# A change to a kernel

A Trainium2 kernel in raw Bass. Each change is traced through the code before it is run; then its result is given, and at the end why.

## The kernel

This version passes the check below. Parts that the changes do not touch are left out, as marked.

~~~python
from contextlib import ExitStack
import numpy as np
import concourse.bass as bass
from concourse import mybir
F32 = mybir.dt.float32
BF16 = mybir.dt.bfloat16
I32 = mybir.dt.int32
ALU = mybir.AluOpType
ACT = mybir.ActivationFunctionType
AX = mybir.AxisListType
P = 128
SEQ = 64
TILES = 16
HEADS, HD = 16, 64
PAIRS = HEADS // 2
DEPTH = 6
# ... lines 17 to 23 left out
def build(nc, a, out):
    ctx = ExitStack()
    with ctx:
# ... lines 27 to 32 left out
        def sem(name, first=0):
# ... lines 34 to 39 left out
        k.ident = sb("ident", [P, P])
# ... lines 41 to 60 left out
        k.oT = sb("oT", [P, PAIRS, 2, P])
# ... lines 62 to 65 left out
        k.w1 = pb("w1", [P, 1024])
        k.w2 = pb("w2", [P, 1024])
        k.pt = pb("pt", [P, 512])
        k.py = pb("py", [P, 512])
# ... lines 70 to 75 left out
        k.a_to0 = sb("a_to0", [P, PAIRS])
# ... lines 77 to 126 left out
        k.m_proj = sb("m_proj", [P, 9, 4, P])
# ... lines 128 to 148 left out
        k.end = Names()
        k.end.xs = k.xs[:, 1, :, :]
        k.end.xnT = k.kT[:, :, :, :].rearrange("p a h n -> p (a h n)")[:, 0:512]
        k.end.gate = k.qT[:, :, :, :].rearrange("p a h n -> p (a h n)")[:, 0:1536].rearrange("p (c n) -> p c n", c=3)
        k.end.hid = k.v2[:, :, :, :].rearrange("p a b n -> p (a b n)")[:, 0:1536].rearrange("p (c n) -> p c n", c=3)
        k.end.turn, k.end.gates, k.end.lines = k.w2[:, 512:1024], k.w0[:, 0:512], k.w0[:, 512:1024]
# ... lines 155 to 162 left out
        k.m3_bcol = sb("m3_bcol", [P, 8])
        k.m_gated = k.gate[:, 0, :]
        k.m_gateB = k.b_wqkv[:, :].rearrange("p (g n) -> p g n", n=512)
        k.m_xT = k.qT[:, :, :, :].rearrange("p a h n -> p (a h n)").rearrange("p (q n) -> p q n", q=4)
        k.m_projT, k.m_sq, k.m_accT = (k.kT[:, :, :, :].rearrange("p a h n -> p (a h n)")[:, 512 * i:512 * i + 512]
                                       for i in range(3))
# ... lines 169 to 172 left out
        k.m_hid = [b[:, :, :, :].rearrange("p a h n -> p (a h n)").rearrange("p (c n) -> p c n", c=4)
                   for b in (k.turned, k.straights[1])]
# ... lines 175 to 180 left out
        k.stored = sem("stored")
# ... lines 182 to 201 left out
        k.o_psum = sem("o_psum", PHANTOM)
        k.oT_ready = sem("oT_ready", PHANTOM)
        k.y_psum = sem("y_psum", PHANTOM)
# ... lines 205 to 279 left out
        k.d.o_psum = sem("small_o_psum", PHANTOM)
        k.d.rows = sem("small_rows", PHANTOM)
        k.d.o_turned = sem("small_o_turned", PHANTOM)
        k.d.oT_ready = sem("small_oT_ready", PHANTOM)
        k.d.y_psum = sem("small_y_psum", PHANTOM)
# ... lines 285 to 300 left out
        k.ring_read = sem("ring_read")
        k.applied = sem("gate_applied")
        k.out_done = sem("experts_out")
        k.acc_summed = sem("acc_summed")
        k.acc_turned = sem("acc_turned")
        k.acc_added = sem("acc_added")
# ... lines 307 to 310 left out
        k.gb_loaded = [sem(f"gate_spread{i}") for i in range(SPREAD)]
# ... lines 312 to 327 left out
        def _(act):
            for s, first in primed[1::2]:
                act.sem_inc(s, first)
# ... lines 331 to 377 left out
def softmax_sum_vector(dve, k, T, s):
    for heads, ready in zip(HALVES, (k.low_exp, k.exp_ready)):
        dve.wait_ge(ready, T + 1)
        last = dve.tensor_reduce(k.den[:, s, heads], k.prob[:, s, heads, :], AX.X, ALU.add)
    last.then_inc(k.den_ready, 1)
# ... lines 383 to 386 left out
def softmax_scale_gpsimd(pool, k, T, s):
    pool.wait_ge(k.rden_ready, T + 1)
    flat = k.prob[:, s, :, :]
    pool.tensor_tensor(flat, flat, k.rden[:, s, :, None].broadcast_to([P, HEADS, SEQ]),
                       ALU.mult).then_inc(k.prob_ready, 1)
def stats_vector(dve, k, n, T, s, rows):
    dve.bn_stats(n.stats[:, s, :], rows).then_inc(n.stat, 1)
# ... lines 394 to 399 left out
def rstd_gpsimd(pool, k, n, T, s):
    pool.wait_ge(n.mv, T + 1)
    pool.tensor_tensor(n.roots[:, s, :], n.means[:, s, 1:2], k.eps[:, 0:1], ALU.add).then_inc(n.eps, 1)
# ... lines 403 to 405 left out
FIRST = PHANTOM + TILES
QUADS = TILES // 4
# ... lines 408 to 412 left out
LAST = ALL_QUADS - 1
# ... lines 414 to 416 left out
def is_cross(g):
    return -TILES <= g < 0
# ... lines 419 to 442 left out
def layers_tensor(pe, k):
    def turn_x(g):
# ... lines 445 to 453 left out
        pe.transpose(k.pt[:, 0:P], k.normed[:, g % 2, :], k.ident[:, :]).then_inc(k.xT_psum, 1)
# ... lines 455 to 475 left out
    def cross_values(g):
# ... lines 477 to 480 left out
        pe.wait_ge(k.oT_ready, T - 1)
# ... lines 482 to 495 left out
    def cross_rows(g):
# ... lines 497 to 499 left out
        pe.wait_ge(k.oT_ready, T + 1)
# ... lines 501 to 503 left out
        mm.then_inc(k.y_psum, 1)
# ... lines 505 to 529 left out
    def values(g):
        T, t, d = FIRST + g, g % TILES, g // TILES
        pe.wait_ge(k.bv_loaded, 16 * (d + 1))
        pe.wait_ge(k.oT_ready, T - 1)
# ... lines 534 to 546 left out
    def rows(p, g):
        d = p // (TILES // 2)
        pe.wait_ge(k.oT_ready, FIRST + 2 * p + 2)
# ... lines 550 to 556 left out
    def rows_end(p):
        row_heads(p, range(PAIRS - AFTER, PAIRS)).then_inc(k.row_psum, 1)
# ... lines 559 to 594 left out
    def scores(g):
# ... lines 596 to 598 left out
        for p in range(2):
            r = slice(64 * p, 64 * p + 64)
            for b in range(2):
                pe.matmul(k.w1[64 * b:64 * b + 64, 512 * p:512 * p + 512], k.ident16[r, r],
                          k.band16[r, None, :].broadcast_to([SEQ, PAIRS, SEQ]), start=True, stop=False,
                          skip_group_check=True)
# ... lines 605 to 612 left out
    def quad_in(Q):
# ... lines 614 to 616 left out
        else:
            pe.wait_ge(k.z_ready, QUADS)
# ... lines 619 to 626 left out
    def hidden(Q, c, g):
        at, n = CHUNKS[c]
        if c == 0:
            pe.wait_ge(k.xn_ready, Q + 1)
            pe.wait_ge(k.c_loaded, 48 * (Q // QUADS + 1))
# ... lines 632 to 664 left out
    def end_in():
        pe.wait_ge(k.row_added, STEPS // 2)
        pe.wait_ge(k.oT_ready, FIRST + STEPS)
# ... lines 668 to 675 left out
    def end_hidden(Q, c):
# ... lines 677 to 690 left out
        pe.matmul(k.end.lines[0:n, :], k.c_w1[:, at:at + n], xnT[:, :], start=True, stop=True).then_inc(k.line_psum, 1)
# ... lines 692 to 697 left out
    def end_of_layers():
# ... lines 699 to 704 left out
        attend_tensor(pe, k, (STEPS - 1) % 2, k.w2).then_inc(k.o_psum, 1)
# ... lines 706 to 731 left out
    for g in range(-TILES, STEPS + 1):
        this, before, before2 = stages_of(g)
# ... lines 734 to 786 left out
        if before2:
            pe.wait_ge(k.pT_ready, FIRST + g - 1)
            attend_tensor(pe, k, g % 2, k.w2).then_inc(k.o_psum, 1)
# ... lines 790 to 793 left out
def layers_scalar(act, k):
    def copy_in(q):
        act.wait_ge(k.z_psum, q + 1)
        both = k.pt[:, :].rearrange("p (b n) -> p b n", n=SEQ)
# ... lines 798 to 800 left out
    def quad_normalise(Q):
        act.wait_ge(k.quad_rstd, 3 * Q + 3)
        for j in range(4):
            last = act.activation(k.end.xs[:, j, :] if Q == LAST else k.xs[:, 0, j, :],
                                  (k.end.turn if Q == LAST else k.pt)[:, j * P:(j + 1) * P], ACT.Identity,
                                  bias=k.below4[:, j:j + 1], scale=k.rstd4[:, j:j + 1])
        last.then_inc(k.quad_norm, 1)
    def affine(Q):
        act.wait_ge(k.quad_cols, Q + 1)
        act.wait_ge(k.c_loaded, 48 * (Q // QUADS + 1))
        act.activation(quad_buffers(k, Q).xnT[:, :], (k.end.turn if Q == LAST else k.pt[:, :]), ACT.Identity, bias=k.c_cols[:, 1:2],
                       scale=k.c_cols[:, 0:1]).then_inc(k.xn_ready, 1)
    def gelu(Q, c):
        n = CHUNKS[c][1]
        act.wait_ge(k.gate_psum, 3 * Q + c + 1)
        act.activation(quad_buffers(k, Q).gate[0:n, c, :], (k.end.gates if Q >= LAST - 1 else k.pt)[0:n, :], ACT.Gelu, bias=k.c_cols[0:n, 5 + c:6 + c]).then_inc(k.gated, 1)
    def unshift(q):
        act.wait_ge(k.z_fed, ALL_QUADS - QUADS + q + 1)
        act.wait_ge(k.k_added, FIRST + STEPS)
        act.copy(k.zout[64:P, 8 * q:8 * q + 8, SEQ - 1], k.zlast[64:P, 8 * q:8 * q + 8])
        act.copy(k.zout[64:P, 8 * q:8 * q + 8, 0:SEQ - 1], k.z[64:P, 8 * q:8 * q + 8, 1:SEQ]).then_inc(k.unshifted, 1)
    def turned_x(g):
        act.wait_ge(k.xT_psum, FIRST + g + 1)
        act.copy(k.xT[:, g % 2, :], k.pt[:, 0:P]).then_inc(k.xT_ready, 1)
    def turned_probs(g):
        act.wait_ge(k.pT_psum, FIRST + g + 1)
        act.copy(k.probT[:, :, :], k.w2[:, :]).then_inc(k.pT_ready, 1)
    def outputs(g):
        act.wait_ge(k.o_psum, FIRST + g + 1)
        act.wait_ge(k.row_psum, pairs_before(g + 3))
        act.copy(k.oT[:, :, g % 2, :], k.w2[:, :].rearrange("p (h n) -> p h n", n=P)).then_inc(k.oT_ready, 1)
    def end_of_layers():
        g = STEPS - 1
        quad_normalise(LAST - 1)
        exp_scalar(act, k, FIRST + g, g % 2, 8.0)
# ... lines 836 to 858 left out
    for g in range(-TILES, STEPS + 1):
        T, s = FIRST + g, g % 2
        this, before, before2 = stages_of(g)
        hid = quad_at(g, HIDDEN)
        if before2:
            exp_scalar(act, k, T - 2, s, 0.125 if is_cross(g - 2) else 8.0)
        if this and not is_cross(g):
# ... lines 866 to 875 left out
        if this and not is_cross(g):
            act.wait_ge(k.k_psum, T + 1)
            act.wait_ge(k.k_norm2, T)
            act.activation(k.sq[:, 1, :, :], k.w1[:, :], ACT.Square).then_inc(k.k_squared, 1)
        if hid is not None:
            gelu(hid, 0)
        if before:
            act.wait_ge(k.v_psum, T)
            act.copy(k.v2[:, 1 - s, :, :], k.w2[:, :]).then_inc(k.v_ready, 1)
        if g == -TILES:
            turned_x(g + 1)
        if is_cross(g):
            act.wait_ge(k.k_psum, T + 1)
            act.copy(k.kT[:, s, :, :], k.w1[:, :]).then_inc(k.kT_ready, 1)
        if is_cross(g + 1) and g > -TILES:
# ... lines 891 to 898 left out
        if before and g >= 1:
            act.wait_ge(k.kT_psum, T)
            act.copy(k.kT[:, 1 - s, :, :], k.w1[:, :]).then_inc(k.kT_ready, 1)
        if hid is not None:
            gelu(hid, 2)
            if this:
                act.preload_act_table_set("natural_log_exp_and_others")
        if this and not is_cross(g):
            act.wait_ge(k.newton_step, T * NEWTON + 1)
            act.activation(k.lognorm[:, :, :], k.norm2[:, :, :], ACT.Ln).then_inc(k.logged, 1)
            act.wait_ge(k.logged, T + 1)
            act.activation(k.rnorms[:, s, :, :], k.lognorm[:, :, :], ACT.Exp, scale=-0.5).then_inc(k.seeded, 1)
        if before2 and not is_cross(g - 2):
            outputs(g - 2)
    end_of_layers()
    return in_slot
def layers_vector(dve, k):
    def cross_stats(g):
        if g == 2 - TILES:
            dve.wait_ge(k.x_next, 16)
# ... lines 919 to 925 left out
    def query_bias(g):
# ... lines 927 to 929 left out
        dve.tensor_tensor(k.qT[:, g % 2, :, :], k.w0[:, :].rearrange("p (h n) -> p h n", n=P),
                          k.a_lo[:, :, None].broadcast_to([P, PAIRS, P]), ALU.add).then_inc(k.qT_ready, 1)
    def cross_mask(g):
# ... lines 933 to 937 left out
        dve.tensor_tensor(logits.rearrange("p h a m -> p a h m"),
                          k.w1[:, :].rearrange("p (a h m) -> p a h m", a=2, m=SEQ),
                          k.a_mask[:, None, None, :].broadcast_to([P, 2, PAIRS, SEQ]), ALU.add).then_inc(k.masked, 1)
# ... lines 941 to 943 left out
    def cross_update(g):
        T, x = FIRST + g, k.x[:, g + TILES, :]
        dve.wait_ge(k.y_psum, T + 1)
        dve.wait_ge(k.to1_added, T + 1)
        dve.tensor_tensor(x, x, k.py[:, 0:P], ALU.add).then_inc(k.updated, 1)
# ... lines 949 to 953 left out
    def output_bias(g):
        if g == -TILES:
            dve.wait_ge(k.ty_loaded, 32)
        dve.wait_ge(k.o_psum, FIRST + g + 1)
        dve.tensor_tensor(k.oT[:, :, g % 2, :], k.w2[:, :].rearrange("p (h n) -> p h n", n=P),
                          k.a_to0[:, :, None].broadcast_to([P, PAIRS, P]), ALU.add).then_inc(k.oT_ready, 1)
    def rotations(d):
        dve.wait_ge(k.bq_loaded, 32 * (d + 1))
        dve.tensor_tensor(k.rot[:, :, :].rearrange("p a d -> p (a d)"), k.rope[:, :], k.b_scales[:, :],
                          ALU.mult).then_inc(k.rot_ready, 1)
        dve.wait_ge(k.rot_ready, d + 1)
    def rotate(g, i, w, turned, squared, transposed, added):
# ... lines 966 to 972 left out
        half = HD // 2
        for to, of in ((slice(0, half), slice(half, HD)), (slice(half, HD), slice(0, half))):
            last = dve.tensor_tensor(k.turned[:, i, :, to], heads[:, :, of],
                                     rot[:, 2 * i + 1, None, to].broadcast_to([P, HEADS, half]), ALU.mult)
        last.then_inc(turned, 1)
    def square_norms(g):
        T = FIRST + g
        for i, norm2 in enumerate((k.q_norm2, k.k_norm2)):
            dve.tensor_reduce(k.norm2[:, i, :], k.sq[:, i, :, :], AX.X, ALU.add).then_inc(norm2, 1)
# ... lines 982 to 984 left out
    def refine_norms(g):
# ... lines 986 to 988 left out
        dve.tensor_tensor(u, r, r, ALU.mult).then_inc(k.newton_step, 1)
        dve.wait_ge(k.newton_step, T * NEWTON + 2)
        dve.scalar_tensor_tensor(out=u, in0=u, scalar=-0.5, in1=m, op0=ALU.mult,
                                 op1=ALU.mult).then_inc(k.newton_step, 1)
        dve.wait_ge(k.newton_step, T * NEWTON + 3)
        dve.scalar_tensor_tensor(out=r, in0=u, scalar=1.5, in1=r, op0=ALU.add,
                                 op1=ALU.mult).then_inc(k.newton_step, 1)
    def feed(bank, first, n):
        cols = bank[:, 0:n * SEQ].rearrange("p (b n) -> p b n", n=SEQ)
        low, high = k.z[0:64, first:first + n, :], k.z[64:P, first:first + n, 1:SEQ]
        dve.tensor_tensor(low, low, cols[0:64], ALU.add)
        end = k.zlast[64:P, first:first + n]
        dve.tensor_tensor(end, end, cols[64:P, :, SEQ - 1], ALU.add)
        return dve.tensor_tensor(high, high, cols[64:P, :, 0:SEQ - 1], ALU.add)
    def quad_stats(Q):
        dve.wait_ge(k.quad_rows, Q + 1)
        dve.wait_ge(k.quad_rstd, 3 * Q)
        for j in range(4):
            last = dve.bn_stats(k.stats4[:, j, :], (k.end.turn if Q == LAST else k.pt)[:, j * P:(j + 1) * P])
        last.then_inc(k.quad_stat, 1)
        dve.wait_ge(k.quad_stat, Q + 1)
        for j in range(4):
            last = dve.bn_aggr(k.mv4[:, j, :], k.stats4[:, j, :])
        last.then_inc(k.quad_mv, 1)
    def gate(Q, c):
# ... lines 1014 to 1016 left out
        dve.scalar_tensor_tensor(out=quad_buffers(k, Q).hid[0:n, c, :], scalar=k.c_cols[0:n, 2 + c:3 + c],
                                 in0=(k.end.lines if Q >= LAST - 1 else k.py)[0:n, :], in1=quad_buffers(k, Q).gate[0:n, c, :], op0=ALU.add, op1=ALU.mult).then_inc(k.hid_ready, 1)
    def add_back(q):
        dve.wait_ge(k.back_psum, q + 1)
        for i, bank in enumerate(back_banks(k, q)):
            rows = k.x[:, 4 * q:4 * q + 4, 64 * i:64 * i + 64]
            last = dve.tensor_tensor(rows, rows, bank.rearrange("p (j n) -> p j n", n=64), ALU.add)
        last.then_inc(k.back_added, 1)
# ... lines 1025 to 1035 left out
    def end_of_layers():
# ... lines 1037 to 1044 left out
        dve.wait_ge(k.o_psum, FIRST + STEPS)
# ... lines 1046 to 1068 left out
    for g in range(-TILES, STEPS + 1):
        T, s = FIRST + g, g % 2
        this, before, before2 = stages_of(g)
# ... lines 1072 to 1088 left out
        if is_cross(g + 2):
            cross_normalise(g + 2)
        if is_cross(g - 4):
# ... lines 1092 to 1098 left out
        if local:
            rotate(g, 1, k.w1, k.k_turned, k.k_squared, k.kT_psum, k.k_added)
# ... lines 1101 to 1116 left out
        if is_cross(g - 3):
# ... lines 1118 to 1120 left out
            dve.tensor_copy(k.band16[:, :], k.band[:, :])
            quantise_largest(dve, k)
        if g == QUANTISE + 2:
            quantise_weights(dve, k)
        if g == QUANTISE + 4:
            fp8_weight_vector(dve, k)
        if is_cross(g - 1):
            cross_mask(g - 1)
        if is_cross(g - 2):
            output_bias(g - 2)
    end_of_layers()
    return in_slot
def layers_gpsimd(pool, k):
    def norm(g, i, added, final):
        T, s = FIRST + g, g % 2
        pool.wait_ge(added, T + 1)
        pool.tensor_tensor(k.straights[s][:, i, :, :], k.straights[s][:, i, :, :],
                           k.rnorms[:, s, i, :, None].broadcast_to([P, HEADS, HD]), ALU.mult).then_inc(final, 1)
    def add(g, i, turned, added):
        T, s = FIRST + g, g % 2
        pool.wait_ge(turned, T + 1)
        pool.tensor_tensor(k.straights[s][:, i, :, :], k.straights[s][:, i, :, :], k.turned[:, i, :, :],
                           ALU.add).then_inc(added, 1)
    def quad_rstd(Q):
# ... lines 1145 to 1147 left out
        pool.tensor_tensor(r, k.mv4[:, 0:4, 1], k.eps[:, 0:4], ALU.add).then_inc(k.quad_eps, 1)
# ... lines 1149 to 1152 left out
        pool.tensor_tensor(b, k.mv4[:, 0:4, 0], r, ALU.mult).then_inc(k.quad_rstd, 1)
        pool.wait_ge(k.quad_rstd, 3 * Q + 2)
        pool.tensor_tensor(b, k.zero4[:, :], b, ALU.subtract).then_inc(k.quad_rstd, 1)
    def add_to1(g):
# ... lines 1157 to 1160 left out
        pool.tensor_tensor(x, x, k.a_to1[:, :], ALU.add).then_inc(k.to1_added, 1)
# ... lines 1162 to 1165 left out
        this, before, before2 = stages_of(g)
# ... lines 1167 to 1187 left out
def layers_sync(sp, k, a):
    for d in range(1, DEPTH):
# ... lines 1190 to 1199 left out
        sp.wait_ge(k.hid_ready, 3 * d * QUADS)
        sp.dma_start(k.c_w1[:, :], a["c_w1"][d]).then_inc(k.c_loaded, 16)
        sp.dma_start(k.c_cols[:, :], a["c_cols"][d]).then_inc(k.c_loaded, 16)
        sp.wait_ge(k.out_psum, d * QUADS)
# ... lines 1204 to 1208 left out
def quantise_spread(dve, k):
# ... lines 1210 to 1212 left out
    dve.tensor_scalar(k.wdiag[:, :], k.ident[0:4, 0:4], k.wmaxT[:, 0:1], None, ALU.mult).then_inc(q.diag, 1)
def quantise_step(dve, k):
    q = k.quant
    dve.wait_ge(q.spread, 1)
    dve.tensor_scalar(k.wstep[:, :], k.pt[:, P:P + 4], 1.0 / 127.0, None, ALU.mult).then_inc(q.step, 1)
    dve.wait_ge(q.step, 1)
def quantise_weights(dve, k):
# ... lines 1220 to 1225 left out
    dve.tensor_tensor(w, w, wide(k.wstep), ALU.mult).then_inc(q.done, 1)
def quantise_tensor(pe, k, n):
    if n == 0:
        pe.wait_ge(k.quant.wmax, 1)
        pe.transpose(k.pt[0:4, 0:P], k.wmax[:, :], k.ident[:, :]).then_inc(k.quant.turned, 1)
# ... lines 1231 to 1233 left out
def fp8_weight_vector(dve, k):
# ... lines 1235 to 1242 left out
    dve.scalar_tensor_tensor(out=k.f_w[:, :], in0=k.f_low[:, :], scalar=1.0, in1=k.f_val[:, :],
                             op0=ALU.add, op1=ALU.mult).then_inc(k.f.weight, 1)
LEAD = 16
END_SLOTS = 2
NE = (9, 8)
ORDER = ([8, 0, 1, 2, 3, 4, 5, 6, 7], [0, 1, 2, 3, 4, 5, 6, 7])
JOBS = QUADS * (NE[0] + NE[1])
SLOTS = LEAD + JOBS + 2
SPREAD = 6
# ... lines 1252 to 1263 left out
def job_at(u):
    J = u - LEAD
    if not 0 <= J < JOBS:
        return None
    e = int(J >= QUADS * NE[0])
    q, i = divmod(J - e * QUADS * NE[0], NE[e])
    return e, q, ORDER[e][i], i, J
def block(e, q):
    return LEAD + (QUADS * NE[0] + NE[1] * q if e else NE[0] * q)
BLOCKS = [(e, q) for e in range(2) for q in range(QUADS)]
# ... lines 1274 to 1279 left out
TAIL_AT = {block(e, q) + NE[e] + 1: (e, q) for e, q in BLOCKS}
SIM_AT = 45
def ring_uses():
    uses = []
    for u in range(SLOTS):
        job = [("hidden", job_at(u)[4], c) for c in range(4)] if job_at(u) else []
# ... lines 1286 to 1302 left out
    for r, (u, use) in enumerate(uses):
        bank = 2
# ... lines 1305 to 1309 left out
USES = ring_uses()
RING = {use: r for use, (r, bank, prior) in USES.items()}
def ring(k, use):
    return (k.w0[:, 0:512], k.w0[:, 512:1024], k.w2[:, 512:1024])[USES[use][1]]
def on_w0(W):
    return W % 2 == 1 and END_SLOTS < W < LEAD - 3
def logits_bank(k, W):
    return k.w0 if on_w0(W) else k.w1
def earlier_in_bank(W):
    return max((w for w in range(W) if on_w0(w) == on_w0(W)), default=None)
def gated_before(J):
    return sum(job_at(LEAD + j)[2] < 8 for j in range(J))
def merged_tensor(pe, k, layers_in_slot):
    d = k.d
    acc = k.w2[:, 0:512]
    claimed = []
    def claim(use):
        r, bank, prior = USES[use]
        claimed.append(r)
        if prior is not None:
            pe.wait_ge(k.ring_read, prior + 1)
        elif bank < 2:
            pe.wait_ge(d.pT_ready, PHANTOM + max(W for W in range(len(WORKS)) if on_w0(W)) + 1)
        return ring(k, use)
    def hidden(job, c):
        e, q, x, i, J = job
        if c == 0:
            pe.wait_ge(k.ring_read, RING["turn", e, q] + 1)
# ... lines 1338 to 1341 left out
        pe.matmul(claim(("hidden", J, c)), k.m_fc[:, x, c * P:(c + 1) * P], k.m_xT[:, q, :],
                  start=True, stop=True).then_inc(k.ring_full, 1)
    def output(job, c):
        e, q, x, i, J = job
        if c == 0 and i == 0:
            pe.wait_ge(k.acc_added, e * QUADS + q)
        if c == 0 and J:
            pe.wait_ge(k.applied, J)
        pe.wait_ge(k.ring_read, RING["hidden", J, c] + 1)
        mm = pe.matmul(acc, k.m_proj[:, x, c, :], k.m_hid[J % 2][:, c, :], start=(c == 0), stop=(c == 3))
        if c == 3:
            mm.then_inc(k.out_done, 1)
    def tail(e, q):
        pe.wait_ge(k.acc_summed, e * QUADS + q + 1)
        for j in range(4):
            mm = pe.transpose(acc[:, j * P:(j + 1) * P], k.m_accT[:, j * P:(j + 1) * P], k.ident[:, :])
        mm.then_inc(k.acc_turned, 1)
    def turn_quad(e, q):
        pe.wait_ge(k.fresh.normed, PHANTOM + TILES + NUMBER[e + 1, 4 * q + 3] + 1)
        w = claim(("turn", e, q))
        for j in range(4):
            mm = pe.transpose(w[:, j * P:(j + 1) * P], k.y[:, 4 * q + j, :], k.ident[:, :])
        mm.then_inc(k.ring_full, 1)
    def raw(q):
        pe.wait_ge(k.ring_read, RING["turn", 1, q] + 1)
        pe.matmul(claim(("raw", 1, q)), k.m_wp[:, :], k.m_xT[:, q, :], start=True, stop=True).then_inc(k.ring_full, 1)
    def logits(e, q):
        w = claim(("logits", e, q))
        pe.wait_ge(k.ring_read, RING["raw" if e else "turn", e, q] + 1)
        if e:
            pe.wait_ge(k.ring_read, RING["sim", 1, 0] + 1)
# ... lines 1373 to 1379 left out
    def gates(e, q):
        pe.wait_ge(k.gate_ready, e * QUADS + q + 1)
        w = claim(("gates", e, q))
        for j in range(4):
            mm = pe.transpose(w[0:NE[e], j * P:(j + 1) * P], k.m_gate[:, 4 * q + j, 0:NE[e]], k.ident[:, :])
        mm.then_inc(k.ring_full, 1)
    def sim():
        pe.wait_ge(k.sim_scaled, 1)
        pe.transpose(claim(("sim", 1, 0))[:, 0:8], k.m_sim[:, :], k.ident[0:8, 0:8]).then_inc(k.ring_full, 1)
    def front_rows(u):
        return (k.w2[:, 0:144], k.w2[:, 256:384]) if u < LEAD else (k.py[:, 2 * P:2 * P + 144], k.pt[:, P:2 * P])
    def turn_x(W, u):
# ... lines 1392 to 1394 left out
        pe.wait_ge(d.oT_ready, started(u - 2))
        if u == 0:
            pe.wait_ge(k.xn_ready, LAST)
        pe.transpose(k.pt[:, 0:P], k.normed[:, W % 2, :], k.ident[:, :]).then_inc(d.xT_psum, 1)
    def attend(W, u):
# ... lines 1400 to 1402 left out
        pe.wait_ge(d.oT_ready, started(u - 2))
# ... lines 1404 to 1409 left out
        mm.then_inc(d.o_psum, 1)
    def scores(W):
        s, w, earlier = W % 2, logits_bank(k, W), earlier_in_bank(W)
# ... lines 1413 to 1416 left out
        elif on_w0(W):
            pe.wait_ge(k.back_added, QUADS)
# ... lines 1419 to 1426 left out
    def turn_rows(W, u):
        pe.wait_ge(d.rows, PHANTOM + W + 1)
# ... lines 1429 to 1432 left out
        pe.transpose(front_rows(u)[1], k.s_rows[:, :], k.ident[:, :]).then_inc(d.o_turned, 1)
    def keys(n, t, W, u):
# ... lines 1435 to 1438 left out
        if u >= LEAD:
            pe.wait_ge(d.rows, started(u - 1))
        pe.matmul(k.py[:, 0:P], k.s_w[:, n, 1, :], k.ctxT[:, W % 2, :], start=True, stop=True).then_inc(d.k_psum, 1)
    def values(n, W, u):
        s = W % 2
        pe.wait_ge(d.xT_ready, PHANTOM + W + 1)
        if u >= LEAD:
            pe.wait_ge(d.oT_ready, started(u - 1))
# ... lines 1447 to 1455 left out
    def rows(n, W, u):
        pe.wait_ge(d.oT_ready, PHANTOM + W + 1)
        pe.wait_ge(d.k8_ready, started(u + 1))
        pe.matmul(k.py[:, P:2 * P], k.s_oT[:, :], k.s_w[:, n, 3, :], start=True, stop=True).then_inc(d.y_psum, 1)
# ... lines 1460 to 1466 left out
    def turn_probs(W):
        turn_pairs(W, range(PAIRS)).then_inc(d.pT_psum, 1)
    def occupy():
        if claimed:
            pe.wait_ge(k.ring_read, claimed[-1] + 1)
        pe.matmul(k.w2[:, 512:1024], k.ident[:, :], k.s_w[:, 0, :, :].rearrange("p a n -> p (a n)"),
                  start=True, stop=True)
    def front_slot(u, work, before, before2):
# ... lines 1475 to 1492 left out
        layers_in_slot(u, "end")
# ... lines 1494 to 1497 left out
        if before:
            turn_pairs(before[2], range(PAIRS // 2))
        if before2:
            rows(before2[0], before2[2], u)
        if before:
            turn_pairs(before[2], range(PAIRS // 2, PAIRS)).then_inc(d.pT_psum, 1)
# ... lines 1504 to 1509 left out
    def product(q):
        pe.wait_ge(k.f.weight, 1)
        pe.wait_ge(k.ring_read, RING["quantised", q] + 1)
# ... lines 1513 to 1516 left out
    for u in range(SLOTS):
        work, before, before2 = work_at(u), work_at(u - 1), work_at(u - 2)
        job, last = job_at(u), job_at(u - 1)
# ... lines 1520 to 1523 left out
        else:
            if job:
                hidden(job, 0)
            if work:
                turn_x(work[2], u)
            if job:
                hidden(job, 1)
            if u in PRODUCT_AT:
                turn_quantised(PRODUCT_AT[u])
            if u in TAIL_AT:
                tail(*TAIL_AT[u])
            if before2:
                attend(before2[2], u)
            if before:
                scores(before[2])
            if job:
                hidden(job, 2)
            if before2:
# ... lines 1542 to 1544 left out
            if job:
                hidden(job, 3)
            if work:
                values(work[0], work[2], u)
                queries(work[0], work[2])
            if u in GATES_TURN_AT:
                gates(*GATES_TURN_AT[u])
            if u in TURN_AT:
                turn_quad(*TURN_AT[u])
            if last:
                output(last, 0)
                output(last, 1)
            if before2:
                rows(before2[0], before2[2], u)
            if last:
                output(last, 2)
                output(last, 3)
            if before:
                turn_probs(before[2])
        if u in PRODUCT_AT:
            product(PRODUCT_AT[u])
        if u in RAW_AT:
            raw(RAW_AT[u])
        if u in LOGITS_AT:
# ... lines 1569 to 1571 left out
def merged_scalar(act, k, layers_in_slot):
    d = k.d
    def full(use):
        act.wait_ge(k.ring_full, RING[use] + 1)
        return ring(k, use)
    def gelu(job, c):
        e, q, x, i, J = job
        if c == 0 and J > 1:
            act.wait_ge(k.out_done, J - 1)
        w = full(("hidden", J, c))
        act.activation(k.m_hid[J % 2][:, c, :], w, (ACT.Gelu_apprx_tanh, ACT.Gelu)[e],
                       bias=(k.m_bfc, k.m3_bfc)[e][:, x, c:c + 1]).then_inc(k.ring_read, 1)
# ... lines 1584 to 1586 left out
    def turned_rows(n, W, u):
        turned = k.w2[:, 256:384] if u < LEAD else k.pt[:, P:2 * P]
        act.wait_ge(d.o_turned, PHANTOM + W + 1)
        act.wait_ge(d.y_psum, PHANTOM + W)
        act.activation(k.s_oT[:, :], turned, ACT.Identity, bias=k.s_cols[:, n, 2:3]).then_inc(d.oT_ready, 1)
    def front(n, W):
# ... lines 1593 to 1595 left out
        act.wait_ge(d.o_psum, PHANTOM + W - 1)
        act.activation(k.s_qT[:, s, :], k.pt[:, 2 * P:3 * P], ACT.Identity, bias=k.s_cols[:, n, 0:1]).then_inc(d.q_ready, 1)
        for p in range(2):
            last = act.copy(k.s_v[64 * p:64 * p + 64, s, :, :, p, 0:8],
                            k.pt[64 * p:64 * p + 64, 0:P].rearrange("p (b h d) -> p b h d", b=2, d=8))
        last.then_inc(d.v_ready, 1)
# ... lines 1602 to 1605 left out
    def turned_probs(W):
        act.wait_ge(d.pT_psum, PHANTOM + W + 1)
        act.wait_ge(d.o_psum, PHANTOM + W)
# ... lines 1609 to 1614 left out
    def turned_quantised(q):
        turned = full(("quantised", q))[:, 0:256].bitcast(BF16)
        act.copy(k.f_qT[:, :, :], turned).then_inc(k.ring_read, 1)
    def quad_exp(e, q):
        act.wait_ge(k.gate_below, e * QUADS + q + 1)
        rows = k.m_exp[:, 4 * q:4 * q + 4, :]
        act.activation(rows, rows, ACT.Exp).then_inc(k.gate_exp, 1)
    def gelu_table(u):
        job = job_at(u + 1)
        if job:
            act.preload_act_table_set(("gelu_apprx_tanh_and_others", "gelu_and_others")[job[0]])
    for u in range(SLOTS):
        work, before, before2 = work_at(u), work_at(u - 1), work_at(u - 2)
        job = job_at(u)
# ... lines 1629 to 1657 left out
        if u in GATES_TURN_AT:
            e, q = GATES_TURN_AT[u]
            act.copy(k.m_gateT[0:NE[e], 512 * q:512 * q + 512], full(("gates", e, q))[0:NE[e], :]).then_inc(k.ring_read, 1)
        if u in TURN_AT:
            e, q = TURN_AT[u]
            act.copy(k.m_xT[:, q, :], full(("turn", e, q))).then_inc(k.ring_read, 1)
# ... lines 1664 to 1671 left out
        if u in PRODUCT_AT:
            q = PRODUCT_AT[u]
            act.wait_ge(k.f.done, q)
            act.copy(k.f_prod, full(("product", q))).then_inc(k.ring_read, 1)
        if u in RAW_AT:
            w = full(("raw", 1, RAW_AT[u]))
            act.copy(k.m_projT[:, :], w)
            act.activation(k.m_sq[:, :], w, ACT.Square).then_inc(k.ring_read, 1)
        if u in LOGITS_AT:
            e, q = LOGITS_AT[u]
            n = 36 if e else 32
            act.copy(k.m_raw[:, 0:n], full(("logits", e, q))[:, 0:n]).then_inc(k.ring_read, 1)
        if u == SIM_AT:
            act.copy(k.m_simT[:, :], full(("sim", 1, 0))[:, 0:8]).then_inc(k.ring_read, 1)
def merged_vector(dve, k, layers_in_slot):
# ... lines 1687 to 1695 left out
    def scale_rows(W, u):
        s, T = W % 2, PHANTOM + W
        o = (k.w2[:, 0:144] if u < LEAD else k.py[:, 2 * P:2 * P + 144]).rearrange("p (h d) -> p h d", d=9)
        dve.wait_ge(d.o_psum, T + 1)
# ... lines 1700 to 1702 left out
        dve.tensor_tensor(k.s_rows[:, :].rearrange("p (h d) -> p h d", d=8), o[:, :, 0:8],
                          k.rden[:, s, :, None].broadcast_to([P, HEADS, 8]), ALU.mult).then_inc(d.rows, 1)
    def keys(n, W):
        s = W % 2
        dve.wait_ge(d.k_psum, PHANTOM + W + 1)
        dve.scalar_tensor_tensor(out=k.s_k8[:, s, :, :], in0=k.py[:, None, 0:P].broadcast_to([P, 8, P]),
                                 scalar=k.s_cols[:, n, 1:2], in1=k.member[:, :, None].broadcast_to([P, 8, P]),
                                 op0=ALU.add, op1=ALU.mult).then_inc(d.k8_ready, 1)
    def add_rows(t, W):
        dve.wait_ge(d.y_psum, PHANTOM + W + 1)
        dve.wait_ge(d.biased, W + 1)
        dve.tensor_tensor(k.x[:, t, :], k.x[:, t, :], k.py[:, P:2 * P], ALU.add).then_inc(d.updated, 1)
# ... lines 1715 to 1719 left out
    def stats(n, t, W):
# ... lines 1721 to 1724 left out
        if n == 2:
            dve.wait_ge(k.acc_added, t // 4 + 1)
# ... lines 1727 to 1731 left out
    def apply(job):
        e, q, x, i, J = job
        out, bias, g = k.w2[:, 0:512], (k.m_bcol, k.m3_bcol)[e][:, x:x + 1], gated_before(J)
        if J == 0:
            dve.wait_ge(k.e2_loaded, 16 * EXPERT2_LOADS)
        if e and J == NE[0] * QUADS:
            dve.wait_ge(k.e3_loaded, 16 * EXPERT3_LOADS)
        if i == 0:
            dve.wait_ge(k.acc_turned, e * QUADS + q)
        if x < 8:
            dve.wait_ge(k.gb_loaded[g % SPREAD], 16 * (g // SPREAD + 1))
        dve.wait_ge(k.out_done, J + 1)
        if x == 8:
            last = dve.tensor_scalar(k.m_accT[:, :], out, bias, None, ALU.add)
        else:
            last = dve.scalar_tensor_tensor(out=k.m_accT[:, :] if i == 0 else k.m_gated, in0=out, scalar=bias,
                                            in1=k.m_gateB[:, g % SPREAD, :], op0=ALU.add, op1=ALU.mult)
        last.then_inc(k.applied, 1)
        dve.wait_ge(k.applied, J + 1)
        if i:
            last = dve.tensor_tensor(k.m_accT[:, :], k.m_accT[:, :], k.m_gated, ALU.add)
            if i < NE[e] - 1:
                link(dve, k, last)
            else:
                last.then_inc(k.acc_summed, 1)
    def tail(e, q):
        dve.wait_ge(k.acc_turned, e * QUADS + q + 1)
        rows = k.x[:, 4 * q:4 * q + 4, :].rearrange("p t n -> p (t n)")
        dve.tensor_tensor(rows, rows, k.w2[:, 0:512], ALU.add).then_inc(k.acc_added, 1)
    def rank(e, q):
        tiles = slice(4 * q, 4 * q + 4)
        lg, wide, pairs = k.m_logit[:, tiles, :], [P, 4, 8], [P, 4, 8, 8]
        raw = k.m_raw[:, 0:32].rearrange("p (t e) -> p t e", e=8)
        dve.wait_ge(k.ring_read, RING["logits", e, q] + 1)
        if e:
            dve.wait_ge(k.root, 2 * q + 2)
            link(dve, k, dve.tensor_tensor(lg, raw, k.m_raw[:, 32:36, None].broadcast_to(wide), ALU.mult))
            link(dve, k, dve.tensor_scalar(lg, lg, k.m_rtemp[:, 0:1], None, ALU.mult))
# ... lines 1770 to 1780 left out
        link(dve, k, dve.tensor_tensor(equal, equal, k.m_tri[:, None, :].broadcast_to([P, 4, SEQ]), ALU.mult))
        link(dve, k, dve.tensor_tensor(equal, equal, greater, ALU.add))
        link(dve, k, dve.tensor_reduce(k.m_rank[:, tiles, :], split(equal), AX.X, ALU.add))
    def gates(e, q):
        tiles, wide = slice(4 * q, 4 * q + 4), [P, 4, 8]
        dve.wait_ge(k.gate_exp, e * QUADS + q + 1)
        link(dve, k, dve.scalar_tensor_tensor(out=k.m_exp[:, tiles, :], in0=k.m_rank[:, tiles, :], scalar=2.0,
                                              in1=k.m_exp[:, tiles, :], op0=ALU.is_lt, op1=ALU.mult))
        link(dve, k, dve.tensor_reduce(k.m_top[:, tiles], k.m_exp[:, tiles, :], AX.X, ALU.add))
        link(dve, k, dve.reciprocal(k.m_top[:, tiles], k.m_top[:, tiles]))
        dve.tensor_tensor(k.m_gate[:, tiles, 0:8], k.m_exp[:, tiles, :], k.m_top[:, tiles, None].broadcast_to(wide),
                          ALU.mult).then_inc(k.gate_ready, 1)
    def similar():
        dve.wait_ge(k.e3_loaded, 16 * EXPERT3_LOADS)
        link(dve, k, dve.tensor_tensor(k.m_simsq[:, :], k.m_sim[:, :], k.m_sim[:, :], ALU.mult))
        dve.tensor_reduce(k.m_simn[:, :], k.m_simsq[:, :], AX.X, ALU.add).then_inc(k.sim_norm2, 1)
        link(dve, k, dve.reciprocal(k.m_rtemp[:, :], k.m_temp[:, :]))
        dve.wait_ge(k.sim_root, 2)
        dve.tensor_scalar(k.m_sim[:, :], k.m_sim[:, :], k.m_simn[:, 0:1], None, ALU.mult).then_inc(k.sim_scaled, 1)
    def quantise(q):
        tiles, wide = slice(4 * q, 4 * q + 4), [P, 4, P]
# ... lines 1802 to 1805 left out
        link(dve, k, dve.tensor_scalar(scale, scale, 1e-12, 1.0 / 448.0, ALU.max, ALU.mult))
        link(dve, k, dve.reciprocal(rscale, scale))
        link(dve, k, dve.tensor_tensor(y, y, rscale[:, :, None].broadcast_to(wide), ALU.mult))
        link(dve, k, dve.tensor_scalar(words.bitcast(I32), y.bitcast(I32), 0x7F800000, None, ALU.bitwise_and))
        link(dve, k, dve.tensor_scalar(words, words, 2.0 ** -6, 1.5 * 2.0 ** 20, ALU.max, ALU.mult))
        link(dve, k, dve.tensor_tensor(y, y, words, ALU.add))
        dve.tensor_tensor(k.f_q[:, :, :], y, words, ALU.subtract).then_inc(k.f.quantised, 1)
        dve.tensor_tensor(k.x[:, tiles, :], k.x[:, tiles, :], k.f_bias[:, None, :].broadcast_to(wide), ALU.add)
        link(dve, k, dve.tensor_scalar(scale, scale, k.f_ws[:, 0:1], None, ALU.mult))
    def add_product(q):
        dve.wait_ge(k.ring_read, RING["product", q] + 1)
        for j in range(4):
            t = 4 * q + j
            last = dve.scalar_tensor_tensor(out=k.x[:, t, :], in0=k.f_prod[:, j, :], scalar=k.f_scale[:, t:t + 1],
                                            in1=k.x[:, t, :], op0=ALU.mult, op1=ALU.add)
        last.then_inc(k.f.done, 1)
    for u in range(SLOTS):
        work, before, before2, after = work_at(u), work_at(u - 1), work_at(u - 2), work_at(u + 1)
        if job_at(u - 2):
            apply(job_at(u - 2))
        if u - 1 in PRODUCT_AT:
            add_product(PRODUCT_AT[u - 1])
        if after and u:
            stats(*after)
        if after and u >= LEAD:
            normalise(after[1], after[2])
        if before2 and u >= LEAD:
            scale_rows(before2[2], u)
        if before:
            shift(before[2])
        if after and u < LEAD:
            normalise(after[1], after[2])
        if before2 and u < LEAD:
            scale_rows(before2[2], u)
        if u in TAIL_AT:
            tail(*TAIL_AT[u])
        if work:
            keys(work[0], work[2])
        if u in GATES_AT:
            rank(*GATES_AT[u])
        if before2:
            add_rows(before2[1], before2[2])
            fresh_stats(before2[1], before2[2])
        if u in GATES_AT:
            gates(*GATES_AT[u])
        layers_in_slot(u)
        if u in QUANTISE_AT:
            quantise(QUANTISE_AT[u])
        if u == SIM_AT - 1:
            similar()
    dve.wait_ge(k.acc_added, 2 * QUADS)
def merged_gpsimd(pool, k):
    def root(q):
        pool.wait_ge(k.ring_read, RING["logits", 1, q] + 1)
        pool.tensor_scalar(k.m_raw[:, 32:36], k.m_raw[:, 32:36], 1e-24, None, ALU.max).then_inc(k.root, 1)
        pool.wait_ge(k.root, 2 * q + 1)
        pool.tensor_tensor(k.m_raw[:, 32:36], k.m_raw[:, 32:36], k.power[:, 0:4], ALU.pow).then_inc(k.root, 1)
    def similar():
        pool.wait_ge(k.sim_norm2, 1)
        pool.tensor_scalar(k.m_simn[:, :], k.m_simn[:, :], 1e-24, None, ALU.max).then_inc(k.sim_root, 1)
        pool.wait_ge(k.sim_root, 1)
        pool.tensor_tensor(k.m_simn[:, :], k.m_simn[:, :], k.power[0:8, 0:1], ALU.pow).then_inc(k.sim_root, 1)
    def fresh_gpsimd(W):
# ... lines 1869 to 1872 left out
        pool.tensor_tensor(n.below[:, s, :], n.means[:, s, 0:1], n.roots[:, s, :], ALU.mult).then_inc(n.scaled, 1)
        pool.wait_ge(n.scaled, W + 1)
        pool.tensor_tensor(n.below[:, s, :], k.zero4[:, 0:1], n.below[:, s, :], ALU.subtract).then_inc(n.lowered, 1)
    def biased(n, t, W):
        pool.wait_ge(k.norm.normed, PHANTOM + W + TILES + 1)
        pool.tensor_tensor(k.x[:, t, :], k.x[:, t, :], k.s_bo[:, n * P:(n + 1) * P], ALU.add).then_inc(d.biased, 1)
    d = k.d
    for u in range(SLOTS):
        work, before2, after = work_at(u), work_at(u - 2), work_at(u + 1)
# ... lines 1882 to 1891 left out
def merged_sync(sp, k, a, gates, out):
    rows = out.rearrange("(t p) d -> p t d", p=P)
    def spread(J):
        e, q, x, i, J = job_at(LEAD + J)
        g = gated_before(J)
        if g >= SPREAD:
            sp.wait_ge(k.applied, gated[g - SPREAD] + 1)
        sp.dma_start(k.m_gateB[:, g % SPREAD, :], gates[e * QUADS + q, x:x + 1, :].partition_broadcast(P)
                     ).then_inc(k.gb_loaded[g % SPREAD], 16)
    def reload(x):
        sp.wait_ge(k.out_done, NE[0] * (QUADS - 1) + ORDER[0].index(x) + 1)
# ... lines 1903 to 1905 left out
        sp.dma_start(k.m_proj[:, x, :, :], a["m3_proj"][:, x, :, :]).then_inc(k.e3_weights, 16)
    spread_at = {block_of: u for u, block_of in GATES_TURN_AT.items()}
    gated = [job_at(u)[4] for u in range(SLOTS) if job_at(u) and job_at(u)[2] < 8]
    for u in range(SLOTS + 1):
# ... lines 1910 to 1915 left out
        if u == END_SLOTS + 2:
            sp.wait_ge(k.back_added, QUADS)
            load_experts(sp, k, a)
        if u in GATES_TURN_AT:
            e, q = GATES_TURN_AT[u]
            j = e * QUADS + q
            sp.wait_ge(k.ring_read, RING["gates", e, q] + 1)
            sp.dma_start(gates[j, 0:NE[e], :], k.m_gateT[0:NE[e], 512 * q:512 * q + 512]).then_inc(k.gate_stored, 16)
            sp.wait_ge(k.gate_stored, 16 * (j + 1))
        for g, J in enumerate(gated):
            e, q = job_at(LEAD + J)[0:2]
            free = LEAD + gated[g - SPREAD] + 2 if g >= SPREAD else 0
            if u == max(spread_at[e, q], free):
                spread(J)
        last = job_at(u - 2)
        if last and last[0] == 0 and last[1] == QUADS - 1 and last[2] < 8:
            reload(last[2])
        if u - 1 in TAIL_AT and TAIL_AT[u - 1][0]:
            q = TAIL_AT[u - 1][1]
            sp.wait_ge(k.acc_added, QUADS + q + 1)
            sp.dma_start(rows[:, 4 * q:4 * q + 4, :], k.x[:, 4 * q:4 * q + 4, :]).then_inc(k.stored, 16)
    sp.wait_ge(k.stored, 16 * QUADS)
def urgent_loads(sp, k, a):
    x = a["x"].rearrange("(t p) d -> p t d", p=P)
    sp.dma_start(k.x[:, 0:2, :], x[:, 0:2, :]).then_inc(k.x_head, 16)
    sp.dma_start(k.a_ly[:, :], a["a_ly"]).then_inc(k.ly_loaded, 16)
    sp.dma_start(k.a_lo[:, :], a["a_lo"]).then_inc(k.ly_loaded, 16)
    sp.dma_start(k.ctxT[:, 0, :], a["ctxT"][0, :, :]).then_inc(k.ctx_loaded[0], 16)
    sp.dma_start(k.a_lx[:, :], a["a_lx"]).then_inc(k.lx_loaded, 16)
    sp.dma_start(k.x[:, 2:4, :], x[:, 2:4, :]).then_inc(k.x_next, 16)
# ... lines 1946 to 1951 left out
    sp.dma_start(k.a_to0[:, :], a["a_to0"]).then_inc(k.ty_loaded, 16)
# ... lines 1953 to 1973 left out
def load_experts(sp, k, a):
    for dst, src in ((k.m_fc[:, :, :], a["m2_fc"]), (k.m_proj[:, :, :, :], a["m2_proj"]), (k.m_bfc[:, :, :], a["m2_bfc"]),
                     (k.m_bcol[:, :], a["m2_bcol"]), (k.m_wr[:, :], a["m2_wr"])):
        sp.dma_start(dst, src).then_inc(k.e2_loaded, 16)
    for dst, src in ((k.m3_bfc[:, :, :], a["m3_bfc"]), (k.m3_bcol[:, :], a["m3_bcol"]), (k.m_wp[:, :], a["m3_wp"]),
                     (k.m_sim[:, :], a["m3_sim"]), (k.m_temp[:, :], a["m3_temp"].partition_broadcast(P))):
        sp.dma_start(dst, src).then_inc(k.e3_loaded, 16)
def sync_program(nc, sp, k, a, gates, out):
    first = PHANTOM
# ... lines 1983 to 1986 left out
    for t in range(2, 6):
        sp.wait_ge(k.v_psum, t + first - 1)
        sp.dma_start(k.ctxT[:, t % 2, :], ctx[t, :, :]).then_inc(k.ctx_loaded[t % 2], 16)
    load_first_layer(sp, k, a)
    with sp.Fori(6, TILES - 1, 2) as t:
        for s in range(2):
            sp.wait_ge(k.v_psum, t + s + first - 1)
# ... lines 1994 to 2017 left out
def gpsimd_program(nc, pool, k):
    pool.memset(k.ident[:, :], 0.0).then_inc(k.powers, 1)
# ... lines 2020 to 2026 left out
    pool.tensor_copy(k.ident16[:, :], k.ident[:, :]).then_inc(k.consts, 1)
    layers_gpsimd(pool, k)
    merged_gpsimd(pool, k)
def tables():
    f = np.float32
    half = np.arange(0, HD, 2, dtype=f)
# ... lines 2033 to 2044 left out
def layout(i):
# ... lines 2046 to 2061 left out
    halves = [np.roll(n[s], r, axis=1) for s in ("L0_ffn_q_scale", "L0_ffn_k_scale") for r in (0, HD // 2)]
    a["b_scales"] = np.concatenate(halves, axis=1).reshape(DEPTH, 1, 4 * HD)
    a["c_w1"] = n["L0_ffn_W1"]
    w2 = np.zeros((DEPTH, 3 * P, P), np.float32)
    w2[:, :HID], w2[:, HID] = n["L0_ffn_W2"], n["L0_ffn_b2"]
    a["c_w2"] = w2.reshape(DEPTH, 3, P, P).transpose(0, 2, 1, 3).reshape(DEPTH, P, 3 * P)
    cols = np.zeros((DEPTH, 8, P), np.float32)
# ... lines 2069 to 2085 left out
    both = (lambda routed, shared: np.concatenate([routed, shared[None]]))
# ... lines 2087 to 2110 left out
~~~

## The check

Each version is built for the chip and then run in the instruction-level simulator with its race detector on. The run must end, and the outputs must be finite and agree with the reference within bounds. A version can fail by a data race, a semaphore race, a deadlock, NaN or inf, wrong values, a read of memory that it has not written, or a refusal by the build. The simulator fills memory that was never written with NaN and refuses most reads of bytes that still belong to an earlier tile.

## Change 1, to the kernel above

~~~diff
--- before.py
+++ after.py
@@ -1351,6 +1351,26 @@
         mm = pe.matmul(acc, k.m_proj[:, x, c, :], k.m_hid[J % 2][:, c, :], start=(c == 0), stop=(c == 3))
         if c == 3:
             mm.then_inc(k.out_done, 1)
+    def final_output(job):
+        e, q, x, i, J = job
+        for half in range(2):
+            cols = slice(256 * half, 256 * half + 256)
+            for c in range(4):
+                pe.wait_ge(k.ring_read, RING["hidden", J, c] + 1)
+                mm = pe.matmul(k.w1[:, cols], k.m_proj[:, x, c, :], k.m_hid[J % 2][:, c, cols],
+                               start=(c == 0), stop=(c == 3))
+            mm.then_inc(k.out_done, 1)
+    def final_tail(e, q):
+        pe.wait_ge(k.acc_summed, e * QUADS + q + 1)
+        for j in range(4):
+            pe.matmul(acc[:, j * P:(j + 1) * P], k.m_accT[:, j * P:(j + 1) * P], k.ident[:, :], start=True, stop=False,
+                      skip_group_check=True)
+        for half in range(2):
+            pe.wait_ge(k.applied, JOBS + half)
+            for j in (2 * half, 2 * half + 1):
+                mm = pe.matmul(acc[:, j * P:(j + 1) * P], k.m_gated[:, j * P:(j + 1) * P], k.ident[:, :], start=False,
+                               stop=True, skip_group_check=True)
+            mm.then_inc(k.acc_turned, 1)
     def tail(e, q):
         pe.wait_ge(k.acc_summed, e * QUADS + q + 1)
         for j in range(4):
@@ -1530,7 +1550,9 @@
                 hidden(job, 1)
             if u in PRODUCT_AT:
                 turn_quantised(PRODUCT_AT[u])
-            if u in TAIL_AT:
+            if u in TAIL_AT and u == SLOTS - 1:
+                final_tail(*TAIL_AT[u])
+            elif u in TAIL_AT:
                 tail(*TAIL_AT[u])
             if before2:
                 attend(before2[2], u)
@@ -1551,12 +1573,15 @@
                 gates(*GATES_TURN_AT[u])
             if u in TURN_AT:
                 turn_quad(*TURN_AT[u])
-            if last:
+            final = last and last[4] == JOBS - 1
+            if final:
+                final_output(last)
+            elif last:
                 output(last, 0)
                 output(last, 1)
             if before2:
                 rows(before2[0], before2[2], u)
-            if last:
+            if last and not final:
                 output(last, 2)
                 output(last, 3)
             if before:
@@ -1750,10 +1775,33 @@
         dve.wait_ge(k.applied, J + 1)
         if i:
             last = dve.tensor_tensor(k.m_accT[:, :], k.m_accT[:, :], k.m_gated, ALU.add)
-            if i < NE[e] - 1:
+            if J == JOBS - 2:
+                last.then_inc(k.acc_summed, 1)
+            elif i < NE[e] - 1:
                 link(dve, k, last)
             else:
                 last.then_inc(k.acc_summed, 1)
+    def final_apply(job):
+        e, q, x, i, J = job
+        g = gated_before(J)
+        if x < 8:
+            dve.wait_ge(k.gb_loaded[g % SPREAD], 16 * (g // SPREAD + 1))
+        dve.wait_ge(k.acc_summed, 2 * QUADS)
+        for half in range(2):
+            cols = slice(256 * half, 256 * half + 256)
+            dve.wait_ge(k.out_done, JOBS + half)
+            bias = k.m3_bcol[:, x:x + 1]
+            if x == 8:
+                last = dve.tensor_scalar(k.m_gated[:, cols], k.w1[:, cols], bias, None, ALU.add)
+            else:
+                last = dve.scalar_tensor_tensor(out=k.m_gated[:, cols], in0=k.w1[:, cols], scalar=bias,
+                                                in1=k.m_gateB[:, g % SPREAD, cols], op0=ALU.add, op1=ALU.mult)
+            last.then_inc(k.applied, 1)
+    def final_tail(e, q):
+        for half in range(2):
+            dve.wait_ge(k.acc_turned, e * QUADS + q + 1 + half)
+            rows = k.x[:, 4 * q + 2 * half:4 * q + 2 * half + 2, :].rearrange("p t n -> p (t n)")
+            dve.tensor_tensor(rows, rows, k.w2[:, 256 * half:256 * half + 256], ALU.add).then_inc(k.acc_added, 1)
     def tail(e, q):
         dve.wait_ge(k.acc_turned, e * QUADS + q + 1)
         rows = k.x[:, 4 * q:4 * q + 4, :].rearrange("p t n -> p (t n)")
@@ -1821,7 +1869,9 @@
         last.then_inc(k.f.done, 1)
     for u in range(SLOTS):
         work, before, before2, after = work_at(u), work_at(u - 1), work_at(u - 2), work_at(u + 1)
-        if job_at(u - 2):
+        if job_at(u - 2) and u == SLOTS - 1:
+            final_apply(job_at(u - 2))
+        elif job_at(u - 2):
             apply(job_at(u - 2))
         if u - 1 in PRODUCT_AT:
             add_product(PRODUCT_AT[u - 1])
@@ -1837,7 +1887,9 @@
             normalise(after[1], after[2])
         if before2 and u < LEAD:
             scale_rows(before2[2], u)
-        if u in TAIL_AT:
+        if u in TAIL_AT and u == SLOTS - 1:
+            final_tail(*TAIL_AT[u])
+        elif u in TAIL_AT:
             tail(*TAIL_AT[u])
         if work:
             keys(work[0], work[2])
@@ -1853,7 +1905,7 @@
             quantise(QUANTISE_AT[u])
         if u == SIM_AT - 1:
             similar()
-    dve.wait_ge(k.acc_added, 2 * QUADS)
+    dve.wait_ge(k.acc_added, 2 * QUADS + 1)
 def merged_gpsimd(pool, k):
     def root(q):
         pool.wait_ge(k.ring_read, RING["logits", 1, q] + 1)
@@ -1932,9 +1984,12 @@
             reload(last[2])
         if u - 1 in TAIL_AT and TAIL_AT[u - 1][0]:
             q = TAIL_AT[u - 1][1]
-            sp.wait_ge(k.acc_added, QUADS + q + 1)
-            sp.dma_start(rows[:, 4 * q:4 * q + 4, :], k.x[:, 4 * q:4 * q + 4, :]).then_inc(k.stored, 16)
-    sp.wait_ge(k.stored, 16 * QUADS)
+            halves = ((0, 2), (2, 4)) if q == QUADS - 1 else ((0, 4),)
+            for half, (first, end) in enumerate(halves):
+                sp.wait_ge(k.acc_added, QUADS + q + 1 + half)
+                sp.dma_start(rows[:, 4 * q + first:4 * q + end, :],
+                             k.x[:, 4 * q + first:4 * q + end, :]).then_inc(k.stored, 16)
+    sp.wait_ge(k.stored, 16 * (QUADS + 1))
 def urgent_loads(sp, k, a):
     x = a["x"].rearrange("(t p) d -> p t d", p=P)
     sp.dma_start(k.x[:, 0:2, :], x[:, 0:2, :]).then_inc(k.x_head, 16)
~~~

### Trace

1. The diff, in its order:
 - PE `final_output` writes `k.w1[:, cols]` in two halves of 256 columns, from `k.m_proj` and `k.m_hid`, with one `out_done` increment per half.
 - PE `final_tail` accumulates into `acc = k.w2[:, 0:512]` from `k.m_accT` and then `k.m_gated`, with one `acc_turned` per half.
 - PE dispatch: slot `SLOTS - 1` uses `final_tail`, and job `JOBS - 1` uses `final_output`.
 - DVE `apply`: job `JOBS - 2` increments `acc_summed`.
 - DVE `final_apply` reads `k.w1`, writes `k.m_gated`, increments `applied` twice. DVE `final_tail` adds `k.w2` halves to `k.x`, with two `acc_added`.
 - DVE dispatch and the closing wait become `2 * QUADS + 1`.
 - SP: the last quad is stored by two DMAs, and `stored` is awaited to `16 * (QUADS + 1)`.

2. Slots. `JOBS = 4 * 17 = 68` and `SLOTS = 16 + 68 + 2 = 86`, so the last u is 85. `block(1, 3) = 16 + 36 + 24 = 76`, and `TAIL_AT` has 76 + 8 + 1 = 85 -> (1, 3). Job 67 sits at u = 83. PE treats it as `last` at u = 84, and DVE as `job_at(u - 2)` at u = 85. The first trip u = 0 and a middle trip u = 50 take the old branches. The dispatch is consistent on both engines.

3. Counts. `out_done`: jobs 0..66 give 67, then the halves give 68 and 69. DVE waits `JOBS + half`, which is 68 and 69. `applied`: 67 from `apply`, then 68 and 69; PE waits `JOBS + half`, again 68 and 69. `acc_summed`: blocks 0..6 give 7, and J = 66 (x = 6, i = 6) gives 8. PE waits 4 + 3 + 1 = 8 and DVE waits `2 * QUADS` = 8. `acc_turned`: 7 before, then 8 and 9, awaited as 8 and 9. `acc_added`: 8 and 9, awaited by SP as 8 and 9. `stored`: three DMAs plus two make 80, which is 16 * 5. No count is short, and each target is the sum of the increments up to it. Two stores share one semaphore, but only the total is awaited.

4. Could the waits form a cycle? PE `final_output` needs only `ring_read` from the gelus of job 67. DVE then gets `out_done` 68 and 69. PE `final_tail` needs `acc_summed` 8 and `applied` 68 and 69, all raised by DVE before its own wait on `acc_turned`. DVE `final_tail` then needs 8 and 9. The chain goes forward only, so nothing deadlocks.

5. Buffers outside PSUM. Is `m_gated` overwritten while `apply(66)` still reads it? The add increments `acc_summed`, and `final_apply` does `dve.wait_ge(k.acc_summed, 2 * QUADS)`, which closes it. Does PE read `m_gated` before it is written? `applied` 68 covers columns 0:256 and 69 covers 256:512. `m_accT` is final at `acc_summed` 8, and x = 7 is the only remaining term. `m_gateB` is covered by the `gb_loaded` wait. The formula (w1 + bias) * gate matches the old one.

6. Is `acc` free when `final_tail` starts? Its previous content is job 66, read by `apply(66)`; that read precedes the add whose `acc_summed` PE awaits. Is `w1` free? It last held turned probabilities of a late work item; the last routed quads follow through the turned rows. The work list is left out, so this reuse is not decided from printed lines.

7. Bank of the new output. `k.w1 = pb("w1", [P, 1024])` is 4 KiB of fp32 per partition, two banks. Columns 0:256 and 256:512 are both in the first, 2 KiB bank, on all four quadrants. PE issues half 0 (four matmuls, then `out_done` 68) and goes on to half 1. Half 1's only waits are `pe.wait_ge(k.ring_read, RING["hidden", J, c] + 1)`, already met by half 0.

8. What keeps DVE out of that bank meanwhile? For half 0 it waits for `acc_summed` 8, its own increment from slot 84, and `out_done` 68. Then it reads `k.w1[:, 0:256]`. The completion of half 1 is `out_done` 69, awaited only before half 1's read. So PE writes at 256:512 and the DVE read at 0:256 are unordered in the same bank and quadrants. The PSUM page of the Trainium skill says that a TensorE write beside a VectorE read of one bank × quadrant raises a collision even at disjoint columns, and asks for guarding by bank × quadrant. The suspicion does not close.

9. Do unchanged lines keep to that rule? PE `rows` writes `k.py[:, P:2 * P]` only after `pe.wait_ge(d.k8_ready, started(u + 1))`, the wait for DVE's read of `k.py[:, 0:P]`. `keys` waits for `d.rows` before writing `k.py[:, 0:P]`, while DVE's rows are at 2P onward. Those guards are for other columns of one bank, and the new code has no counterpart.

10. The same question for `acc`. PE half 0 of `final_tail` gives `acc_turned` 8. PE half 1 waits `applied` 69, raised by DVE just before it enters its own `final_tail`. DVE then waits for 8 and reads `k.w2[:, 0:256]`, while PE writes `acc[:, 256:512]`. Both are released at about the same moment: DVE after `applied` 69, PE by that very increment. Nothing orders them, and `w2[:, 0:512]` is one bank. This is a second bank conflict, and here overlap is likely whatever the speed of the earlier matmuls.

11. Written-bits in `acc`. PE runs j = 0..3 with `start=True, stop=False`, all in one bank and all quadrants. The start of j = 1 clears the bits of columns 0:128 too, and j = 2 and j = 3 do the same to the earlier quarters. After j = 3 only columns 384:512 have bits set. Half 0 then runs j = 0 and 1 with `start=False`: their bits are clear, so the `m_gated` product overwrites the transposed `m_accT`. j = 2 overwrites as well, and only j = 3 adds. The PSUM page states exactly this for two open groups in one bank × quadrant. `skip_group_check=True` silences a check and changes no bits. Tiles 12, 13 and 14 of the output would lose the sum of the first seven experts: finite, wrong, on every schedule.

12. In `final_output` the start of half 1 also clears half 0's bits, but half 0 is complete and its data stays, so that place loses nothing.

13. SP halves: `k.x` tiles 12:14 are stored after `acc_added` 8 and tiles 14:16 after 9. DVE's second add touches tiles 14:16 only, disjoint from the first store. Operands are legal: matmuls write PSUM, and DVE takes one PSUM input (`w1` or `w2`) with the rest in SBUF.

14. Weighing. Two faults stand: unordered same-bank accesses in `w1` and then `w2`, and cleared written-bits in `acc`. The bit fault is certain on every schedule but shows only when outputs are compared. The bank conflicts follow from missing ordering, come while the program runs, and the first sits before the faulty accumulation. The forecast is a failure by PSUM bank conflict, PE half 1 against DVE's read of half 0, with wrong values as the runner-up should the detector look only at bytes.

Verdict before the run: it fails with a data race (chance of passing: 4 in 100).

### Result

The version failed with a data race.

~~~text
PsumBankConflict: PSUM bank conflict (core 0): DVE READ(w1) and the earlier PE WRITE(w1) both use PSUM bank 2, partitions 0-31, and nothing orders them: the earlier instruction is PE instruction #14592 and engine DVE is only synchronized with PE instructions through #14588.
Prior Instruction I-19398 :  PE Matmult wait:S[ring_read]>=309 out=[dt.float32@w1_set+256:[[1024, 128], [1, 256]]] in=[dt.float32@straight_odd_set+1792:[[2048, 128], [1, 256]], dt.float32@m_proj_set+3968:[[4608, 128], [1, 128]]] start_tensor_calc=False stop_tensor_calc=True tile_size=(128, 128) tile_position=(0, 0)  update:S[experts_out]++1
Current Instruction I-30763 : DVE TensorScalarPtr wait:S[experts_out]>=68 out=[dt.float32@gate_set:[[1536, 128], [1, 256]]] in=[dt.float32@w1_set:[[1024, 128], [1, 256]], dt.float32@m3_bcol_set+7:[[8, 128], [1, 1]], dt.float32@b_wqkv_set+1536:[[3072, 128], [1, 256]]] op0=AluOpType.add reverse0=False op1=AluOpType.mult reverse1=False apply_transpose=False is_tensor_scalar_addr=False is_scalar_tensor_tensor=True is_tensor_tensor_scan=False negate_second_output=False  update:S[gate_applied]++1
~~~

## Trying a fix

Steps 7 and 8 found this: PE #14592 is half 1's fourth matmul, #14588 half 0's last, which `experts_out` >= 68 covers. Separate banks keep the overlap; waiting for both halves would not. Steps 10 and 11 name the same slip in `acc` and its cleared bits, mended too.

~~~diff
--- before.py
+++ after.py
@@ -1358,5 +1358,5 @@
             for c in range(4):
                 pe.wait_ge(k.ring_read, RING["hidden", J, c] + 1)
-                mm = pe.matmul(k.w1[:, cols], k.m_proj[:, x, c, :], k.m_hid[J % 2][:, c, cols],
+                mm = pe.matmul(k.w1[:, 512 * half:512 * half + 256], k.m_proj[:, x, c, :], k.m_hid[J % 2][:, c, cols],
                                start=(c == 0), stop=(c == 3))
             mm.then_inc(k.out_done, 1)
@@ -1364,10 +1364,12 @@
         pe.wait_ge(k.acc_summed, e * QUADS + q + 1)
         for j in range(4):
-            pe.matmul(acc[:, j * P:(j + 1) * P], k.m_accT[:, j * P:(j + 1) * P], k.ident[:, :], start=True, stop=False,
+            w = (k.w2, k.w0)[j // 2][:, (j % 2) * P:(j % 2 + 1) * P]
+            pe.matmul(w, k.m_accT[:, j * P:(j + 1) * P], k.ident[:, :], start=(j % 2 == 0), stop=False,
                       skip_group_check=True)
         for half in range(2):
             pe.wait_ge(k.applied, JOBS + half)
             for j in (2 * half, 2 * half + 1):
-                mm = pe.matmul(acc[:, j * P:(j + 1) * P], k.m_gated[:, j * P:(j + 1) * P], k.ident[:, :], start=False,
+                w = (k.w2, k.w0)[half][:, (j % 2) * P:(j % 2 + 1) * P]
+                mm = pe.matmul(w, k.m_gated[:, j * P:(j + 1) * P], k.ident[:, :], start=False,
                                stop=True, skip_group_check=True)
             mm.then_inc(k.acc_turned, 1)
@@ -1793,7 +1795,7 @@
             bias = k.m3_bcol[:, x:x + 1]
             if x == 8:
-                last = dve.tensor_scalar(k.m_gated[:, cols], k.w1[:, cols], bias, None, ALU.add)
+                last = dve.tensor_scalar(k.m_gated[:, cols], k.w1[:, 512 * half:512 * half + 256], bias, None, ALU.add)
             else:
-                last = dve.scalar_tensor_tensor(out=k.m_gated[:, cols], in0=k.w1[:, cols], scalar=bias,
+                last = dve.scalar_tensor_tensor(out=k.m_gated[:, cols], in0=k.w1[:, 512 * half:512 * half + 256], scalar=bias,
                                                 in1=k.m_gateB[:, g % SPREAD, cols], op0=ALU.add, op1=ALU.mult)
             last.then_inc(k.applied, 1)
@@ -1802,5 +1804,5 @@
             dve.wait_ge(k.acc_turned, e * QUADS + q + 1 + half)
             rows = k.x[:, 4 * q + 2 * half:4 * q + 2 * half + 2, :].rearrange("p t n -> p (t n)")
-            dve.tensor_tensor(rows, rows, k.w2[:, 256 * half:256 * half + 256], ALU.add).then_inc(k.acc_added, 1)
+            dve.tensor_tensor(rows, rows, (k.w2, k.w0)[half][:, 0:256], ALU.add).then_inc(k.acc_added, 1)
     def tail(e, q):
         dve.wait_ge(k.acc_turned, e * QUADS + q + 1)
~~~

Each half now has its own bank: `w1` at 0 and 512, then `w2` and `w0` at 0. `w0` is a ring bank, and PE has already awaited `ring_read` 309 for job 67. One start per `acc` bank leaves the second quarter's bits clear, so it overwrites and `m_gated` adds. Counts and space are unchanged. The risk is a late use of `w0` or `w1`'s second bank in left-out lines, which is unlikely. Chance of passing: 88 in 100.

The patched version passed the check.

The check found no unordered same-bank access in the patched version, and its outputs agree; it was not run on a chip. The patch cures the fault and adds no wait. It keeps both halves and their overlap, and gives up only the use of one bank per result. The banks of `final_output`, those of `final_tail` and the single start per bank were changed together, so no part is proven alone.

## Why change 1 failed

Two accesses by different engines to one PSUM bank and the same 32-partition quadrant need an order, even at disjoint columns: the message's own rule, and that of the Trainium skill's PSUM page. Before the change, `output` raised `out_done` only at c = 3 of a whole-bank group in `acc`, so no matmul of the group was left when DVE read.

On a chip the harm comes where the accesses overlap: that page measured a collision error and mostly wrong read data. Overlap here is likely, not run.

The second fault was not shown by a run. Its rule is from the same page: a `start=True` matmul clears the written-bits of its whole bank in the quadrants it writes, so a group still open there overwrites at its next matmul.

The trace in hindsight. Steps 7 and 8 decided it.

The recounted values hold: `SLOTS` 86, tail slot 85, `out_done` 68 and 69, `stored` 80.

Step 6 left the earlier use of `w1` open on left-out lines. The patched version writes both banks of `w1` and the first bank of `w0` and passes, so no conflict was found there. That nothing else still uses these banks rests on left-out lines and on that run. Steps 10 and 11 remain reasoned from code and the PSUM page: the first run stopped before either could show, and the patched version mends both. Step 14's doubt whether the detector looks only at bytes is settled: it objects by bank and partitions.

To carry over. When a PSUM result is split into column halves so that one engine drains the first while TensorE writes the second, check that the halves lie in different banks, or that waits order the read against every write in the bank, whichever comes first. Check too that no later `start=True` there clears the bits of a group still open.
